# A change to a kernel

A Trainium2 kernel in raw Bass. Each change is traced through the code before it is run; then its result is given, and at the end why.

## The inputs

From the reference program:

~~~python
kernel_name = 'mk_xattn_ffn_d2_seqx_r4_8a31a8'
~~~

The reference program's inputs, by name, type and shape:

~~~text
x: float32 [16, 256, 256]
ctx_768: float32 [16, 256, 192]
mask_BxS_bk0: bool [16, 256]
L0_xattn_q_w: float32 [256, 256]
L0_xattn_q_b: float32 [256]
L0_xattn_kv_w: float32 [192, 512]
L0_xattn_kv_b: float32 [512]
L0_xattn_proj_w: float32 [256, 256]
L0_xattn_proj_b: float32 [256]
L0_ffn_w_gate: float32 [704, 256]
L0_ffn_w_up: float32 [704, 256]
L0_ffn_w_down: float32 [256, 704]
L1_xattn_Wq: float32 [256, 256]
L1_xattn_Wkv: float32 [512, 192]
L1_ffn_ternary_weight: int32 [256, 256]
L1_ffn_bias: float32 [256]
L1_ffn_act_scale: float32 []
~~~

## The kernel

This version passes the check below. Parts that the changes do not touch are left out, as marked.

~~~python
from contextlib import ExitStack
import concourse.bass as bass
from concourse import mybir
F32 = mybir.dt.float32
F16 = mybir.dt.float16
I32 = mybir.dt.int32
U8 = mybir.dt.uint8
ALU = mybir.AluOpType
ACT = mybir.ActivationFunctionType
AX_X = mybir.AxisListType.X
P = 128
B, N, C = 16, 256, 256
CC = 192
H, D = 16, 16
I = 704
BLK = 16
T = N // P
KC = C // P
CK = CC // 2
IC = 6
IP = IC * P
# ... lines 22 to 24 left out
MROW = 96
MSC = 64.0
SCALE = float(D) ** -0.5
EPS = 1e-5
WS = 64.0
HS = 16.0
# ... lines 31 to 38 stand in the diff
def fp4_quantize(nc, step, need, src, blocks, sc, f0, f1, r16, hi, lo, gain):
    n = blocks
    amax, scale, inv, t1, sh, scaled, sh16, sl16 = [c[:, 0:n] for c in sc]
    wide = lambda a: a.rearrange("p (b k) -> p b k", k=BLK)
    rep = lambda a: a.unsqueeze(2).to_broadcast([P, n, BLK])
    vec = nc.vector
    s_amax = step(vec.tensor_reduce(amax, wide(src), AX_X, ALU.max, apply_absolute_value=True))
    need(s_amax)
    s_scale = step(vec.tensor_scalar(scale, amax, 1.0 / 6.0, 1e-12, ALU.mult, ALU.max))
    need(s_scale)
    s_inv = step(vec.reciprocal(inv, scale))
    s_scaled = step(vec.tensor_scalar(scaled, scale, gain, None, ALU.mult))
    need(s_inv)
    s_xn = step(vec.tensor_tensor(wide(f0), wide(src), rep(inv), ALU.mult))
    need(s_scaled)
    s_t1 = step(vec.scalar_tensor_tensor(t1, scaled, 2.0 ** 15 + 1, scaled, ALU.mult, ALU.subtract))
# ... lines 55 to 57 left out
    s_sh = step(vec.scalar_tensor_tensor(sh, scaled, 2.0 ** 15 + 1, t1, ALU.mult, ALU.subtract))
    need(s_abs)
    s_t = step(vec.tensor_scalar(f1, f1, 2.0 ** 22, 1.5 * 2.0 ** 22, ALU.mult, ALU.max))
    need(s_sh)
    s_sl16 = step(vec.tensor_tensor(sl16, scaled, sh, ALU.subtract))
    s_sh16 = step(vec.tensor_copy(sh16, sh))
    need(s_t)
    s_sum = step(vec.scalar_tensor_tensor(f0, f0, 1.0 - 2.0 ** -22, f1, ALU.mult, ALU.add))
    need(s_sum)
    s_grid = step(vec.tensor_tensor(r16, f0, f1, ALU.subtract))
# ... lines 68 to 71 left out
def two_layers(nc, x, ctx_768, mask, q_w, q_b, kv_w, kv_b, proj_w, proj_b, w_gate, w_up, w_down,
               wq1, wkv1, wt, bias1, act_scale, out):
    q_dram = [nc.dram_tensor(f"q{l}_parts", [2, H, D, N], F16, kind="Internal").ap() for l in (0, 1)]
    k_dram = [nc.dram_tensor(f"k{l}_parts", [2, H, D, N], F16, kind="Internal").ap() for l in (0, 1)]
    mask = mask.bitcast(U8)
    with ExitStack() as ctx:
        sems = {}
        def sem(name):
            if name not in sems:
                sems[name] = ctx.enter_context(nc.semaphore(name))
            return sems[name]
        def sb(name, shape, dt=F32, stack=ctx):
            return stack.enter_context(nc.sbuf_tensor(name, shape, dt))
        banks = ctx.enter_context(nc.psum_tensor("banks", [P, 8, 512], F32))
        bank = lambda n: banks[:, n, :]
# ... lines 87 to 93 left out
        w_gu = sb("w_gu", [P, 2, KC, 2 * I], F16)
        w_dn = sb("w_dn", [P, 2, IC, C], F16)
        w_t = sb("w_t", [P, KC, C], F16)
# ... lines 97 to 102 left out
        k_parts = [sb(f"k_parts{l}", [P, 2, 2, N], F16) for l in (0, 1)]
        x_in = sb("x_in", [P, T, C])
        c_in = sb("c_in", [P, T, CC])
        ctxT = sb("ctxT", [CK + 1, 2, 2, N], F16)
        stacks = [[sb(f"{a}_stack{l}", [P, H, N], F16) for a in "qk"] for l in (0, 1)]
        v_aug = [sb(f"v_aug{l}", [P, T, H, HB]) for l in (0, 1)]
        v1_next = sb("v1_next", [P, T, C])
        xb = sb("xb", [P, T, C])
        x1 = sb("x1", [P, T, C])
        x2 = sb("x2", [P, T, C])
        oT = sb("oT", [P, 4, N])
        hid = sb("hid", [P, T, I])
        hq = sb("hq", [P, T, 2, IP], F16)
        qsc = [sb(f"qsc{n}", [P, 96]) for n in range(6)]
        qsc += [sb(f"qsc16_{n}", [P, 96], F16) for n in range(2)]
        PER = {"x_loaded": 16, "c_loaded": 16, "m_loaded": 16, "scores_ready": 32, "max_taken": 32,
               "sT_filled": 32, "probs_ready": 32, "pv_done": 8, "o_bank_read": 4,
               "hq_ready": 2, "hid_ready": 4, "o0_rsum": 2, "o1_rsum": 2, "x3_ready": 2, "out_stored": 16, "dve_chain": 40}
        for n in range(SHARED):
            PER[f"misc_filled{n}"] = PER[f"misc_read{n}"] = len(MISC) // SHARED
# ... lines 123 to 134 stand in the diff
            nat_q0 = sb("nat_q0", [P, KC, C], F32, own)
            nat_pj = sb("nat_pj", [P, KC, C], F32, own)
            nat_q1 = sb("nat_q1", [P, KC, C], F32, own)
            nat_kv0 = sb("nat_kv0", [CK + 1, 2, 2 * C], F32, own)
            nat_kv1 = sb("nat_kv1", [P, 4, CC], F32, own)
            nat_gu = [sb(f"nat_gu{n}", [P, IC, C], F32, own) for n in (0, 1)]
# ... lines 141 to 143 left out
            g0 = sb("setup_f0", [P, IC * C], F32, own)
            g1 = sb("setup_f1", [P, IC * C], F32, own)
            g16 = sb("setup_r", [P, IC * C], F16, own)
            parts = sb("setup_parts", [P, 2, IC * C], F16, own)
# ... lines 148 to 151 left out
            def _(sp):
                for name, n in PER.items():
                    sp.sem_inc(sem(name), n)
                sp.wait_ge(sem("nat_zeroed"), 4)
                for name, dst, src in (
                    ("gu0", nat_gu[0][:, 0:IC - 1, :], w_gate[0:whole, :].rearrange("(c p) n -> p c n", p=P)),
                    ("gu0", nat_gu[0][0:I - whole, IC - 1, :], w_gate[whole:I, :]),
                    ("gu1", nat_gu[1][:, 0:IC - 1, :], w_up[0:whole, :].rearrange("(c p) n -> p c n", p=P)),
                    ("gu1", nat_gu[1][0:I - whole, IC - 1, :], w_up[whole:I, :]),
# ... lines 161 to 171 left out
                ):
                    sp.dma_start(dst, src).then_inc(sem("nat_" + name), 16)
# ... lines 174 to 186 left out
            def _(pool):
                nc.gpsimd.memset(nat_gu[0][:, IC - 1, :], 0.0).then_inc(sem("nat_zeroed"), 1)
                nc.gpsimd.memset(nat_gu[1][:, IC - 1, :], 0.0).then_inc(sem("nat_zeroed"), 1)
# ... lines 190 to 219 left out
            def _(dve):
# ... lines 221 to 229 left out
                def split(w, nat):
                    link(nc.vector.tensor_copy(w[:, 0, :, :], nat))
                    nc.vector.tensor_tensor(w[:, 1, :, :], nat, w[:, 0, :, :], ALU.subtract)
# ... lines 233 to 241 left out
                for n, (w, rows, lo_too) in enumerate(((w_q1, P, True), (w_kv1, CK, True),
                                                       (w_kv1, CK, True), (w_t, P, False))):
                    dve.wait_ge(sem("tr32_ready"), n + 1)
                    if n == 0 or n == 3:
                        src = bank(n).rearrange("p (c m) -> p c m", c=KC)
                        hi, lo = (w[:, 0, :, :], w[:, 1, :, :]) if lo_too else (w[:, :, :], None)
                    else:
                        src = banks[0:CK, n, :]
# ... lines 250 to 253 left out
                for n in range(3):
                    src = nat_gu[n][:, :, :].rearrange("p c n -> p (c n)") if n < 2 else \
                        nat_dn[:, :, :].rearrange("p c n -> p (c n)")
                    dve.wait_ge(sem("nat_dn") if n == 2 else sem(f"nat_gu{n}"), 16 if n == 2 else 32)
                    fp4_quantize(nc, step, need, src, IC * C // BLK, qsc, g0[:, :], g1[:, :], g16[:, :],
                                 parts[:, 0, :], parts[:, 1, :], WS).then_inc(sem("parts_ready"), 1)
# ... lines 260 to 271 left out
            def _(pe):
                pe.wait_ge(sem("ident_ready"), 2)
                pe.wait_ge(sem("nat_q1"), 16)
                for c in range(KC):
                    for o in range(KC):
                        last = nc.tensor.transpose(bank(0)[:, c * C + o * P:c * C + (o + 1) * P],
# ... lines 278 to 286 left out
                for c in range(KC):
                    for o in range(KC):
                        last = nc.tensor.transpose(bank(3)[:, c * C + o * P:c * C + (o + 1) * P],
                                                   nat_tf[:, o, c * P:(c + 1) * P], ident[:, :])
                last.then_inc(sem("tr32_ready"), 1)
                for n in range(3):
                    pe.wait_ge(sem("parts_ready"), n + 1)
                    for p in range(2):
                        for k in range(2):
                            t16 = bank(4 + (n * 4 + p * 2 + k) % 4).bitcast(F16)
                            for c in range(IC):
                                at = (c * KC + k) * P if n < 2 else (k * IC + c) * P
                                last = nc.tensor.transpose(t16[:, c * P:(c + 1) * P],
                                                           parts[:, p, at:at + P], ident16[:, :])
                            last.then_inc(sem("tr16_ready"), 1)
        m_in = sb("m_in", [P, T], U8)
        m_f = sb("m_f", [P, T])
        p_y = sb("p_y", [P, T, C])
# ... lines 305 to 312 stand in the diff
        o_nT = sb("o_nT", [P, 2, KC, N], F16)
        f_y = sb("f_y", [P, T, C])
        f_q = sb("f_q", [P, 2, T, C], F16)
        f_qT = sb("f_qT", [P, 2, KC, N], F16)
        silu = sb("silu", [P, 2, GC])
        full = {n: sb(f"full_{n}", [P, 2, N]) for n in ("K1", "CT", "PX", "PK", "PQ", "OX", "QX", "Q1")}
        f0 = sb("f0", [P, I])
        f1 = sb("f1", [P, I])
        r16 = sb("r16", [P, I], F16)
        hqT = sb("hqT", [P, 2, IC, N], F16)
        q_y = sb("q_y", [P, T, C])
        q_yT = sb("q_yT", [P, 2, KC, N], F16)
        x3 = sb("x3", [P, T, C])
        x3b = sb("x3b", [P, T, C])
        l_y = sb("l_y", [P, T, C])
        l_x = sb("l_x", [P, T, C], F16)
        l_xT = sb("l_xT", [P, KC, N], F16)
        res = sb("res", [P, T, C])
        stats = {s: sb(f"stats_{s}", [P, T, 6]) for s in "PFQL"}
        mean_var = {s: sb(f"mean_var_{s}", [P, T, 2]) for s in "PFQL"}
# ... lines 333 to 336 left out
        def ready(eng, name, i, k=None):
            per = PER[name]
            eng.wait_ge(sem(name), i * per + (per if k is None else k))
            if eng is nc.sync:
                settle(eng)
        def before(eng, name, i):
            eng.wait_ge(sem(name), i * PER[name])
            if eng is nc.sync:
                settle(eng)
        def settle(eng):
            eng.sem_inc(sem("settled"), 1)
        def bank_of(name):
            return 5 + MISC.index(name) % SHARED
        def wait_free(eng, name, i):
            at = MISC.index(name)
            ready(eng, f"misc_read{at % SHARED}", i, at // SHARED)
        def filled(ins, name):
            ins.then_inc(sem(f"misc_filled{MISC.index(name) % SHARED}"), 1)
        def wait_filled(eng, name, i):
            at = MISC.index(name)
            ready(eng, f"misc_filled{at % SHARED}", i, at // SHARED + 1)
        def read(ins, name):
            ins.then_inc(sem(f"misc_read{MISC.index(name) % SHARED}"), 1)
        def wait_read(eng, name, i):
            at = MISC.index(name)
            ready(eng, f"misc_read{at % SHARED}", i, at // SHARED + 1)
# ... lines 363 to 365 left out
        def _(sp):
            def store_parts(which, l):
                parts, dram = (q_parts, q_dram) if which == "q" else (k_parts, k_dram)
                sp.dma_start(dram[l].rearrange("c (m h) d t -> (h d) c m t", m=2),
                             parts[l][:, :, :, :]).then_inc(sem(f"{which}_stored{l}"), 16)
            def fill_stack(which, l):
                dram, dst = (q_dram, 0) if which == "q" else (k_dram, 1)
                for s in range(4):
# ... lines 374 to 383 stand in the diff
                fill_stack("k", 1)
                before(sp, "m_f_ready", i)
                before(sp, "Q_rstd_m", i)
                with nc.allow_non_contiguous_dma(reason="256 bytes"):
                    sp.dma_start(m_in[:, :], mask[((i + B - 3) & (B - 1)), :].rearrange("(t p) -> p t", p=P)
                                 ).then_inc(sem("m_loaded"), 16)
                ready(sp, "k_stack1", i)
                before(sp, "k_part_lo1", i)
                store_parts("k", 1)
# ... lines 393 to 404 stand in the diff
                sp.dma_start(out[((i + B - 4) & (B - 1)), :, :].rearrange("(t p) c -> p t c", p=P),
                             res[:, :, :]).then_inc(sem("out_stored"), 16)
                ready(sp, "q_part_lo1", i)
                before(sp, "q_stack1", i)
# ... lines 409 to 426 stand in the diff
                sp.wait_ge(sem(f"q_stored{l}"), 16 * (PASSES + 1))
        @block.tensor
        def _(pe):
            def transpose32(name, src, rows, i):
                wait_free(pe, name, i)
                for c in range(2):
                    for t in range(T):
                        last = nc.tensor.transpose(
                            banks[0:rows, bank_of(name), c * N + t * P:c * N + (t + 1) * P],
                            src[:, t, c * rows:(c + 1) * rows], ident[:, :])
                filled(last, name)
            def transpose16(name, srcs, rows, i):
                wait_free(pe, name, i)
                t16 = bank(bank_of(name)).bitcast(F16)
                for n, s in enumerate(srcs):
                    last = nc.tensor.transpose(t16[0:rows, n * P:(n + 1) * P], s, ident16[:, :])
                filled(last, name)
            def product(dst, a, b, chunks):
                terms = [(p_a, p_b, c) for c in chunks for p_a, p_b in ((0, 0), (1, 0), (0, 1))]
                for n, (p_a, p_b, c) in enumerate(terms):
                    last = nc.tensor.matmul(dst, a(p_a, c), b(p_b, c), start=(n == 0), stop=(n == len(terms) - 1))
                return last
            def features(name, w, xT, rows, i):
                wait_free(pe, name, i)
                for m in range(2):
                    last = product(bank(bank_of(name))[:, m * N:(m + 1) * N],
# ... lines 453 to 455 left out
            def tokens(name, xT, w, rows, at, i):
                wait_free(pe, name, i)
                for t in range(T):
                    last = product(bank(bank_of(name))[:, t * C:(t + 1) * C],
                                   lambda p, c: xT[0:rows[c], p, c, t * P:(t + 1) * P],
                                   lambda p, c: w[0:rows[c], p, c, at:at + C], range(len(rows)))
                filled(last, name)
            def scores(l, n, i):
                t, pair = n % T, n // T
                at = MAXIMA.index((l, n))
                ready(pe, "max_taken", i, at - 1)
                for k in range(2):
                    h = 2 * pair + k
                    last = nc.tensor.matmul(bank(at % 2)[:, k * N:(k + 1) * N],
                                            stacks[l][0][0:MROW, h, t * P:(t + 1) * P],
                                            stacks[l][1][0:MROW, h, :], start=True, stop=True)
                last.then_inc(sem("scores_ready"), 1)
            def scores_t(l, h, i):
                ready(pe, "probs_ready", i, l * H + h - 1)
                for c in range(T):
                    last = nc.tensor.matmul(bank(2 + h % 2)[:, c * N:(c + 1) * N],
                                            stacks[l][1][0:MROW + 2, h, c * P:(c + 1) * P],
                                            stacks[l][0][0:MROW + 2, h, :], start=True, stop=True)
                last.then_inc(sem("sT_filled"), 1)
            def values(l, g, c, i):
                if c == 0:
                    ready(pe, "probs_ready", i, l * H + 4 * g + 4)
                    if g % 2 == 0:
                        ready(pe, "o_bank_read", i, 2 * l + g // 2)
                for j in range(4):
                    h = 4 * g + j
                    last = nc.tensor.matmul(bank(O_BANK)[j * HB:(j + 1) * HB, (g % 2) * N:(g % 2 + 1) * N],
                                            v_aug[l][:, c, h, :], probs[:, h % 8, c * N:(c + 1) * N],
# ... lines 489 to 498 stand in the diff
                wait_free(pe, name, i)
                for g in range(4):
                    last = nc.tensor.transpose(bank(bank_of(name))[:, g * P:(g + 1) * P],
                                               oT[:, g, t * P:(t + 1) * P], ident[:, :])
                filled(last, name)
            def hidden_t(t, i):
                for p in range(2):
                    transpose16(f"HT{t}" + "hl"[p], [hq[:, t, p, c * P:(c + 1) * P] for c in range(IC)], P, i)
            def gate_up(t, c, i):
                for name, off in ((f"G{t}{c}", 0), (f"U{t}{c}", I)):
                    wait_free(pe, name, i)
                    last = product(bank(bank_of(name))[:, 0:GC],
# ... lines 511 to 523 stand in the diff
                ready(pe, "P_y", i)
                transpose32("PX", p_y, P, i)
                before(pe, "o_bank_read", i)
# ... lines 527 to 540 stand in the diff
                o_rows("OT0", 0, i)
                o_rows("OT1", 1, i)
                ready(pe, "hq_ready", i, 2)
                hidden_t(1, i)
# ... lines 545 to 551 stand in the diff
                wait_free(pe, "LF", i)
                for t in range(T):
                    for c in range(KC):
                        last = nc.tensor.matmul(bank(bank_of("LF"))[:, t * C:(t + 1) * C],
                                                l_xT[:, c, t * P:(t + 1) * P],
                                                w_t[:, c, :], start=(c == 0), stop=(c == KC - 1))
                filled(last, "LF")
                ready(pe, "o_nT_lo", i)
                tokens("PJ", o_nT, w_pj, (P, P), 0, i)
                ready(pe, "k_stack0", i)
                ready(pe, "q_stack0", i)
                for n in range(4):
# ... lines 564 to 570 stand in the diff
                features("K1", w_kv1, ctxT, (CK, CK), i)
# ... lines 572 to 597 stand in the diff
            def exp(l, g, i):
                for h in range(4 * g, 4 * g + 4):
                    at = l * H + h
                    ready(act, "sT_filled", i, at + 1)
                    if h % 4 == 0:
                        ready(act, "pv_done", i, l * 4 + g - 1)
                    nc.scalar.activation(probs[:, h % 8, :], bank(2 + h % 2), ACT.Exp, scale=SCALE
                                         ).then_inc(sem("probs_ready"), 1)
            def copy_o(l, half, i):
                wait_filled(act, "OT1" if l else "RO1", i)
                ready(act, "pv_done", i, 4 * l + 2 * half + 2)
                nc.scalar.activation(oT[:, 2 * half:2 * half + 2, :],
                                     bank(O_BANK).rearrange("p (g n) -> p g n", g=2), ACT.Copy
                                     ).then_inc(sem("o_bank_read"), 1)
            def halves(name, rows=P):
                return banks[0:rows, bank_of(name), :].rearrange("p (c n) -> p c n", c=2)
            def hi_and_full(name, hi, rows, i):
                wait_filled(act, name, i)
                nc.scalar.activation(hi, halves(name, rows), ACT.Copy)
                read(nc.scalar.activation(full[name][0:rows, :, :], halves(name, rows), ACT.Copy), name)
# ... lines 618 to 623 stand in the diff
                           lambda b: b[:, 0:IP].rearrange("p (c n) -> p c n", c=IC), i)
            def silu_of(t, c, i):
                ready(act, "hid_ready", i, 2 * t + c - 1)
                wait_filled(act, f"G{t}{c}", i)
                read(nc.scalar.activation(silu[:, c, :], bank(bank_of(f"G{t}{c}"))[:, 0:GC], ACT.Silu,
                                          scale=1.0 / WS), f"G{t}{c}")
            with act.Fori(1, PASSES + 1) as i:
                wait_filled(act, "V1", i)
                ready(act, "v_aug1_ready", i)
                read(nc.scalar.activation(v1_next[:, :, :], halves("V1"), ACT.Copy), "V1")
                exp(0, 0, i)
# ... lines 635 to 644 stand in the diff
                    for m in range(2):
# ... lines 646 to 653 stand in the diff
                                          bank(bank_of("PV")).rearrange("p (t h d) -> p t h d", t=T, h=H),
                                          ACT.Copy), "PV")
                hidden_T(1, i)
                hi_and_full("OX", o_nT[:, 0, :, :], P, i)
                copy16("XI", l_xT[:, :, :].rearrange("p c n -> p (c n)"), lambda b: b[:, 0:KC * N], i)
                hi_and_full("QX", q_yT[:, 0, :, :], P, i)
                before(act, "q_stored1", i)
                hi_and_full("Q1", q_parts[1][:, 0, :, :], P, i)
# ... lines 662 to 678 stand in the diff
            def norm(s, dst, i, factor=None):
                x_ = {"P": x_in, "F": x1, "Q": x2, "L": x3}[s]
                ready(pool, f"{s}_mv", i)
                settle(pool)
                nc.gpsimd.tensor_scalar(var_eps[s][:, :], mean_var[s][:, :, 1], EPS, None, ALU.add
                                        ).then_inc(sem(f"{s}_ve"), 1)
                nc.gpsimd.tensor_scalar(neg_mean[s][:, :], mean_var[s][:, :, 0], -1.0, None, ALU.mult
                                        ).then_inc(sem(f"{s}_nm"), 1)
                ready(pool, f"{s}_ve", i)
                nc.gpsimd.tensor_tensor(rstd[s][:, :], var_eps[s][:, :], minus_half[:, :], ALU.pow
                                        ).then_inc(sem(f"{s}_rstd"), 1)
                ready(pool, f"{s}_rstd", i)
                r = rstd[s]
                if factor is not None:
                    r = rstd_m[s]
                    nc.gpsimd.tensor_tensor(r[:, :], rstd[s][:, :], factor, ALU.mult
                                            ).then_inc(sem(f"{s}_rstd_m"), 1)
                    ready(pool, f"{s}_rstd_m", i)
                ready(pool, f"{s}_nm", i)
                settle(pool)
                for t in range(T):
                    nc.gpsimd.tensor_scalar(dst[:, t, :], x_[:, t, :], neg_mean[s][:, t:t + 1], r[:, t:t + 1],
                                            ALU.add, ALU.mult).then_inc(sem(f"{s}_y"), 1)
            def lo_of(name, lo, hi, rows, ready_name, i):
                wait_read(pool, name, i)
# ... lines 704 to 715 stand in the diff
                wait_read(pool, "RO1", i)
                for t in range(T):
                    nc.gpsimd.tensor_tensor(x3[:, t, :], x2[:, t, :], o_n[:, t, :], ALU.add
                                            ).then_inc(sem("x3_ready"), 1)
                lo_of("PQ", q_parts[0][:, 1, :, :], q_parts[0][:, 0, :, :], P, "q_part_lo0", i)
                norm("L", l_y, i, asc_inv[:, 0:1].to_broadcast([P, T]))
                lo_of("OX", o_nT[:, 1, :, :], o_nT[:, 0, :, :], P, "o_nT_lo", i)
                for t in range(T):
                    ins = nc.gpsimd.tensor_tensor(x3b[:, t, :], x3[:, t, :], b1[:, :], ALU.add)
                ins.then_inc(sem("x3b_ready"), 1)
                ready(pool, "m_loaded", i)
                settle(pool)
                nc.gpsimd.tensor_copy(m_f[:, :], m_in[:, :]).then_inc(sem("m_f_ready"), 1)
                ready(pool, "m_f_ready", i)
                norm("Q", q_y, i, m_f[:, :])
                norm("F", f_y, i)
                lo_of("QX", q_yT[:, 1, :, :], q_yT[:, 0, :, :], P, "q_yT_lo", i)
                for t in range(T):
                    ins = nc.gpsimd.tensor_tensor(xb[:, t, :], x_in[:, t, :], pb[:, :], ALU.add)
                ins.then_inc(sem("xb_ready"), 1)
                lo_of("Q1", q_parts[1][:, 1, :, :], q_parts[1][:, 0, :, :], P, "q_part_lo1", i)
                lo_of("K1", k_parts[1][:, 1, :, :], k_parts[1][:, 0, :, :], P, "k_part_lo1", i)
# ... lines 738 to 750 stand in the diff
                ready(dve, "scores_ready", i, at + 1)
# ... lines 752 to 765 stand in the diff
                nc.vector.reciprocal(rsum[:, t, :], o[:, :, D]).then_inc(sem(f"o{l}_rsum"), 1)
                ready(dve, f"o{l}_rsum", i, t + 1)
                read(nc.vector.tensor_tensor(o_n[:, t, :].rearrange("p (h d) -> p h d", h=H), o[:, :, 0:D],
                                             rsum[:, t, :].unsqueeze(2).to_broadcast([P, H, D]), ALU.mult), name)
            def hidden(t, c, i):
                wait_read(dve, f"G{t}{c}", i)
                wait_filled(dve, f"U{t}{c}", i)
                ins = nc.vector.scalar_tensor_tensor(hid[:, t, c * GC:(c + 1) * GC],
                                                     bank(bank_of(f"U{t}{c}"))[:, 0:GC], 1.0 / WS,
                                                     silu[:, c, :], ALU.mult, ALU.mult)
                read(ins, f"U{t}{c}")
                wait_read(dve, f"U{t}{c}", i)
                dve.sem_inc(sem("hid_ready"), 1)
            with dve.Fori(1, PASSES + 1) as i:
# ... lines 780 to 782 left out
                    return chain[0]
                def need(n):
                    ready(dve, "dve_chain", i, n)
                def quantize_hidden(t):
# ... lines 787 to 811 stand in the diff
                read(nc.vector.scalar_tensor_tensor(
                    res[:, :, :].rearrange("p t c -> p (t c)"), bank(bank_of("LF")), asc[:, 0:1],
                    x3b[:, :, :].rearrange("p t c -> p (t c)"), ALU.mult, ALU.add), "LF")
                wait_filled(dve, "PJ", i)
# ... lines 816 to 837 stand in the diff
        "L1_xattn_Wkv", "L1_ffn_ternary_weight", "L1_ffn_bias", "L1_ffn_act_scale"]
def kernel(**inputs):
    import numpy as _np
    import concourse.bacc as _bacc
# ... lines 842 to 853 left out
    args.append(nc.dram_tensor("out_0", (B, N, C), F32, kind="ExternalOutput").ap())
# ... lines 855 to 857 left out
~~~

## The check

Each version is built for the chip and then run in the instruction-level simulator with its race detector on. The run must end, and the outputs must be finite and agree with the reference within bounds. A version can fail by a data race, a semaphore race, a deadlock, NaN or inf, wrong values, a read of memory that it has not written, or a refusal by the build. The simulator fills memory that was never written with NaN and refuses most reads of bytes that still belong to an earlier tile.

## Change 1, to the kernel above

~~~diff
--- before.py
+++ after.py
@@ -31,8 +31,8 @@
 LAG = 3
 PASSES = B + LAG
 MAGIC = 1.5 * 2.0 ** 23
-MISC = """V1 CT PX RO0 RO1 PK PQ HT0h HT0l PV OT0 OT1 HT1h HT1l OX DN XI LF PJ QX Q1 K1 FT
-          G00 U00 G01 U01 G10 U10 G11 U11 QM PM""".split()
+MISC = """V1 CT PX RO0 RO1 HT0h HT0l PK DN0 PQ PV OT0 OT1 HT1h HT1l OX DN1 XI LF PJ QX Q1 K1 FT
+          G00 U00 PMa G01 U01 G10 U10 G11 U11 QMa QMb PMb""".split()
 SHARED = 3
 MAXIMA = [(0, n) for n in range(8)] + [(1, n) for n in range(16)] + [(0, n) for n in range(8, 16)]
 assert len(MISC) % SHARED == 0
@@ -123,12 +123,14 @@
         for l in (0, 1):
             PER[f"q_stored{l}"] = PER[f"k_stored{l}"] = 16
             PER[f"q_stack{l}"] = PER[f"k_stack{l}"] = 64
-            PER[f"m_stack{l}"] = 32
+            for f in "ab":
+                PER[f"m_stack{l}{f}"] = 32
+                PER[f"m_part_hi{l}{f}"] = PER[f"m_parts_ready{l}{f}"] = 1
         for s in "PFQL":
             PER[f"{s}_stats"] = PER[f"{s}_mv"] = PER[f"{s}_y"] = 2
             PER[f"{s}_nm"] = PER[f"{s}_ve"] = PER[f"{s}_rstd"] = 1
         once = ("ctxT_lo k_part_lo1 p_yT_lo k_part_lo0 q_part_lo0 o_nT_lo f_q_ready l_x_ready m_f_ready "
-                "m_part_hi0 m_part_hi1 m_parts_ready0 m_parts_ready1 v_aug1_ready x3b_ready xb_ready "
+                "v_aug1_ready x3b_ready xb_ready "
                 "Q_rstd_m L_rstd_m q_yT_lo q_part_lo1")
         PER.update((name, 1) for name in once.split())
         with ExitStack() as own:
@@ -305,8 +307,8 @@
         p_yT = sb("p_yT", [P, 2, KC, N], F16)
         q_parts = [sb(f"q_parts{l}", [P, 2, 2, N], F16) for l in (0, 1)]
         negmax = [sb(f"negmax{l}", [P, T, H]) for l in (0, 1)]
-        m_parts = [sb(f"m_parts{l}", [P, T, 2, H], F16) for l in (0, 1)]
-        m_T = [sb(f"m_T{l}", [2 * H, N], F16) for l in (0, 1)]
+        m_parts = [[sb(f"m_parts{l}{f}", [P, T, 2, H // 2], F16) for f in "ab"] for l in (0, 1)]
+        m_T = [[sb(f"m_T{l}{f}", [H, N], F16) for f in "ab"] for l in (0, 1)]
         probs = sb("probs", [P, 8, T * N])
         rsum = sb("rsum", [P, T, H])
         o_n = sb("o_n", [P, T, C])
@@ -374,10 +376,12 @@
                     c = s // 2 if which == "q" else s % 2
                     sp.dma_start(stacks[l][dst][s * D:(s + 1) * D, :, :],
                                  dram[l][c].rearrange("h d t -> d h t")).then_inc(sem(f"{which}_stack{l}"), 16)
-            def load_max(l):
+            def load_max(l, f):
+                heads = slice("ab".index(f) * H // 2, ("ab".index(f) + 1) * H // 2)
                 for c in range(2):
-                    sp.dma_start(stacks[l][0][MROW + c:MROW + c + 1, :, :],
-                                 m_T[l][c * H:(c + 1) * H, :]).then_inc(sem(f"m_stack{l}"), 16)
+                    sp.dma_start(stacks[l][0][MROW + c:MROW + c + 1, heads, :],
+                                 m_T[l]["ab".index(f)][c * H // 2:(c + 1) * H // 2, :]
+                                 ).then_inc(sem(f"m_stack{l}{f}"), 16)
             with sp.Fori(1, PASSES + 1) as i:
                 before(sp, "pv_done", i)
                 before(sp, "k_stored1", i)
@@ -393,12 +397,12 @@
                 ready(sp, "k_part_lo0", i)
                 before(sp, "k_stack0", i)
                 store_parts("k", 0)
+                ready(sp, "q_part_lo0", i)
+                before(sp, "q_stack0", i)
+                store_parts("q", 0)
                 ready(sp, "k_stored0", i)
                 ready(sp, "pv_done", i, 4)
                 fill_stack("k", 0)
-                ready(sp, "q_part_lo0", i)
-                before(sp, "q_stack0", i)
-                store_parts("q", 0)
                 ready(sp, "q_stored0", i)
                 fill_stack("q", 0)
                 wait_read(sp, "LF", i)
@@ -409,18 +413,19 @@
                 store_parts("q", 1)
                 ready(sp, "q_stored1", i)
                 fill_stack("q", 1)
+                wait_read(sp, "PMa", i)
+                load_max(0, "a")
                 ready(sp, "xb_ready", i)
                 sp.dma_start(x_in[:, :, :], x[(i & (B - 1)), :, :].rearrange("(t p) c -> p t c", p=P)
                              ).then_inc(sem("x_loaded"), 16)
                 sp.dma_start(c_in[:, :, :], ctx_768[(i & (B - 1)), :, :].rearrange("(t p) c -> p t c", p=P)
                              ).then_inc(sem("c_loaded"), 16)
-                wait_read(sp, "QM", i)
-                load_max(1)
-                wait_read(sp, "PM", i)
-                load_max(0)
+                for l, f in ((1, "a"), (1, "b"), (0, "b")):
+                    wait_read(sp, "PQ"[l] + "M" + f, i)
+                    load_max(l, f)
             sp.wait_ge(sem("x_loaded"), 16 * (PASSES + 2))
             sp.wait_ge(sem("c_loaded"), 16 * (PASSES + 2))
-            sp.wait_ge(sem("m_stack0"), PER["m_stack0"] * (PASSES + 1))
+            sp.wait_ge(sem("m_stack0b"), PER["m_stack0b"] * (PASSES + 1))
             sp.wait_ge(sem("out_stored"), 16 * (PASSES + 1))
             for l in (0, 1):
                 sp.wait_ge(sem(f"k_stored{l}"), 16 * (PASSES + 1))
@@ -489,10 +494,12 @@
                                             start=(c == 0), stop=(c == T - 1), skip_group_check=True)
                 if c == T - 1:
                     last.then_inc(sem("pv_done"), 1)
-            def attend(l, g, i):
+            def attend(l, g, i, maxima_of=()):
                 for j in range(4):
                     if g < 4:
                         scores_t(l, 4 * g + j, i)
+                    if j < len(maxima_of):
+                        scores(*maxima_of[j], i)
                     if g > 0 and j in (1, 2):
                         values(l, g - 1, j - 1, i)
             def o_rows(name, t, i):
@@ -511,13 +518,21 @@
                                    lambda p, k: f_qT[:, p, k, t * P:(t + 1) * P],
                                    lambda p, k: w_gu[:, p, k, off + c * GC:off + (c + 1) * GC], range(KC))
                     filled(last, name)
-            def max_t(name, l, i):
-                ready(pe, f"m_parts_ready{l}", i)
-                transpose16(name, [m_parts[l][:, t, :, :].rearrange("p c h -> p (c h)") for t in range(T)],
-                            2 * H, i)
+            def max_t(l, f, i):
+                ready(pe, f"m_parts_ready{l}{f}", i)
+                transpose16("PQ"[l] + "M" + f,
+                            [m_parts[l]["ab".index(f)][:, t, :, :].rearrange("p c h -> p (c h)")
+                             for t in range(T)], H, i)
+            def down(t, i):
+                name = f"DN{t}"
+                wait_free(pe, name, i)
+                filled(product(bank(bank_of(name))[:, 0:C],
+                               lambda p, c: hqT[:, p, c, t * P:(t + 1) * P],
+                               lambda p, c: w_dn[:, p, c, :], range(IC)), name)
             with pe.Fori(1, PASSES + 1) as i:
                 tokens("V1", ctxT, w_kv1, (CK, CK), C, i)
-                before(pe, "m_stack0", i)
+                before(pe, "m_stack0a", i)
+                before(pe, "m_stack0b", i)
                 attend(0, 0, i)
                 ready(pe, "c_loaded", i)
                 transpose32("CT", c_in, CK, i)
@@ -527,14 +542,16 @@
                 o_rows("RO0", 0, i)
                 o_rows("RO1", 1, i)
                 attend(0, 1, i)
+                ready(pe, "hq_ready", i, 1)
+                hidden_t(0, i)
+                attend(0, 2, i)
                 ready(pe, "ctxT_lo", i)
                 features("PK", w_kv0, ctxT, (CK + 1, CK), i)
-                attend(0, 2, i)
+                attend(0, 3, i)
+                wait_read(pe, "HT0l", i)
+                down(0, i)
                 ready(pe, "p_yT_lo", i)
                 features("PQ", w_q0, p_yT, (P, P), i)
-                attend(0, 3, i)
-                ready(pe, "hq_ready", i, 1)
-                hidden_t(0, i)
                 attend(0, 4, i)
                 tokens("PV", ctxT, w_kv0, (CK + 1, CK), C, i)
                 ready(pe, "o_bank_read", i, 2)
@@ -545,7 +562,7 @@
                 wait_read(pe, "OT1", i)
                 transpose32("OX", o_n, P, i)
                 wait_read(pe, "HT1l", i)
-                tokens("DN", hqT, w_dn, (P,) * IC, 0, i)
+                down(1, i)
                 ready(pe, "l_x_ready", i)
                 transpose16("XI", [l_x[:, t, c * P:(c + 1) * P] for c in range(KC) for t in range(T)], P, i)
                 wait_read(pe, "XI", i)
@@ -564,7 +581,7 @@
                     scores(0, n, i)
                 ready(pe, "Q_y", i)
                 transpose32("QX", q_y, P, i)
-                for n in range(4, 8):
+                for n in range(4, 6):
                     scores(0, n, i)
                 ready(pe, "q_yT_lo", i)
                 features("Q1", w_q1, q_yT, (P, P), i)
@@ -572,26 +589,32 @@
                 ready(pe, "f_q_ready", i)
                 transpose16("FT", [f_q[:, p, t, c * P:(c + 1) * P] for p in range(2) for c in range(KC)
                                    for t in range(T)], P, i)
+                for n in range(6, 8):
+                    scores(0, n, i)
                 wait_read(pe, "FT", i)
                 ready(pe, "k_stack1", i)
                 for k in range(4):
                     gate_up(k // 2, k % 2, i)
                     if k == 0:
+                        max_t(0, "a", i)
                         ready(pe, "q_stack1", i)
-                    for n in range(4 * k, 4 * k + 4):
+                    for n in range(2 * k, 2 * k + 2):
                         scores(1, n, i)
                 for n in range(8, 12):
+                    scores(1, n, i)
+                    if n == 9:
+                        max_t(1, "a", i)
+                ready(pe, "m_stack1a", i)
+                ready(pe, "v_aug1_ready", i)
+                attend(1, 0, i, [(1, n) for n in range(12, 16)])
+                attend(1, 1, i, [(0, n) for n in range(8, 12)])
+                max_t(1, "b", i)
+                for n in range(12, 14):
                     scores(0, n, i)
-                max_t("QM", 1, i)
-                for n in range(12, 16):
-                    scores(0, n, i)
-                ready(pe, "m_stack1", i)
-                ready(pe, "v_aug1_ready", i)
-                attend(1, 0, i)
-                attend(1, 1, i)
-                max_t("PM", 0, i)
-                attend(1, 2, i)
+                ready(pe, "m_stack1b", i)
+                attend(1, 2, i, [(0, n) for n in range(14, 16)])
                 attend(1, 3, i)
+                max_t(0, "b", i)
                 attend(1, 4, i)
         @block.scalar
         def _(act):
@@ -618,6 +641,9 @@
             def copy16(name, dst, src, i):
                 wait_filled(act, name, i)
                 read(nc.scalar.activation(dst, src(bank(bank_of(name)).bitcast(F16)), ACT.Copy), name)
+            def copy_max(l, f, i):
+                before(act, f"m_stack{l}{f}", i)
+                copy16("PQ"[l] + "M" + f, m_T[l]["ab".index(f)][:, :], lambda b: b[0:H, 0:N], i)
             def hidden_T(t, i):
                 for p in range(2):
                     copy16(f"HT{t}" + "hl"[p], hqT[:, p, :, t * P:(t + 1) * P],
@@ -635,10 +661,12 @@
                 hi_and_full("CT", ctxT[0:CK, 0, :, :], CK, i)
                 hi_and_full("PX", p_yT[:, 0, :, :], P, i)
                 exp(0, 1, i)
+                hidden_T(0, i)
+                exp(0, 2, i)
+                copy_o(0, 0, i)
                 before(act, "k_stored0", i)
                 hi_and_full("PK", k_parts[0][:, 0, :, :], P, i)
-                exp(0, 2, i)
-                copy_o(0, 0, i)
+                exp(0, 3, i)
                 before(act, "q_stored0", i)
                 wait_filled(act, "PQ", i)
                 for dst in (q_parts[0][:, 0, :, :], full["PQ"]):
@@ -646,8 +674,6 @@
                         ins = nc.scalar.activation(dst[:, m, :], bank(bank_of("PQ"))[:, m * N:(m + 1) * N],
                                                    ACT.Identity, bias=qb[:, m:m + 1])
                 read(ins, "PQ")
-                exp(0, 3, i)
-                hidden_T(0, i)
                 copy_o(0, 1, i)
                 wait_filled(act, "PV", i)
                 read(nc.scalar.activation(v_aug[0][:, :, :, 0:D],
@@ -662,17 +688,19 @@
                 ready(act, "k_stored1", i)
                 hi_and_full("K1", k_parts[1][:, 0, :, :], P, i)
                 copy16("FT", f_qT[:, :, :, :].rearrange("p a c n -> p (a c n)"), lambda b: b, i)
-                for k in range(4):
-                    silu_of(k // 2, k % 2, i)
-                before(act, "m_stack1", i)
-                copy16("QM", m_T[1][:, :], lambda b: b[0:2 * H, 0:N], i)
+                silu_of(0, 0, i)
+                copy_max(0, "a", i)
+                silu_of(0, 1, i)
+                silu_of(1, 0, i)
+                silu_of(1, 1, i)
+                copy_max(1, "a", i)
                 exp(1, 0, i)
                 exp(1, 1, i)
-                before(act, "m_stack0", i)
-                copy16("PM", m_T[0][:, :], lambda b: b[0:2 * H, 0:N], i)
+                copy_max(1, "b", i)
                 exp(1, 2, i)
                 copy_o(1, 0, i)
                 exp(1, 3, i)
+                copy_max(0, "b", i)
                 copy_o(1, 1, i)
         @block.gpsimd
         def _(pool):
@@ -704,12 +732,12 @@
                 nc.gpsimd.tensor_tensor(lo, full[name][0:rows, :, :], hi, ALU.subtract
                                         ).then_inc(sem(ready_name), 1)
             with pool.Fori(1, PASSES + 1) as i:
+                norm("P", p_y, i)
                 before(pool, "pv_done", i)
                 settle(pool)
                 nc.gpsimd.tensor_copy(v_aug[1][:, :, :, 0:D],
                                       v1_next[:, :, :].rearrange("p t (h d) -> p t h d", h=H)
                                       ).then_inc(sem("v_aug1_ready"), 1)
-                norm("P", p_y, i)
                 lo_of("CT", ctxT[0:CK, 1, :, :], ctxT[0:CK, 0, :, :], CK, "ctxT_lo", i)
                 lo_of("PX", p_yT[:, 1, :, :], p_yT[:, 0, :, :], P, "p_yT_lo", i)
                 lo_of("PK", k_parts[0][:, 1, :, :], k_parts[0][:, 0, :, :], P, "k_part_lo0", i)
@@ -738,13 +766,17 @@
         @block.vector
         def _(dve):
             chain = [0]
-            def statistics(s, src, i):
-                for t in range(T):
-                    nc.vector.bn_stats(stats[s][:, t, :], src[:, t, :]).then_inc(sem(f"{s}_stats"), 1)
-                for t in range(T):
-                    ready(dve, f"{s}_stats", i, t + 1)
-                    settle(dve)
-                    nc.vector.bn_aggr(mean_var[s][:, t, :], stats[s][:, t, :]).then_inc(sem(f"{s}_mv"), 1)
+            def statistics_of(s, src, t, i):
+                nc.vector.bn_stats(stats[s][:, t, :], src[:, t, :]).then_inc(sem(f"{s}_stats"), 1)
+                ready(dve, f"{s}_stats", i, t + 1)
+                settle(dve)
+                nc.vector.bn_aggr(mean_var[s][:, t, :], stats[s][:, t, :]).then_inc(sem(f"{s}_mv"), 1)
+            def add_down(t, i):
+                wait_filled(dve, f"DN{t}", i)
+                read(nc.vector.scalar_tensor_tensor(x2[:, t, :], bank(bank_of(f"DN{t}"))[:, 0:C],
+                                                    1.0 / (WS * HS), x1[:, t, :], ALU.mult, ALU.add), f"DN{t}")
+                wait_read(dve, f"DN{t}", i)
+                statistics_of("Q", x2, t, i)
             def maxima(l, n, i):
                 t, pair = n % T, n // T
                 at = MAXIMA.index((l, n))
@@ -752,14 +784,16 @@
                 nc.vector.tensor_reduce(negmax[l][:, t, 2 * pair:2 * pair + 2],
                                         bank(at % 2).rearrange("p (h k) -> p h k", h=2), AX_X, ALU.max,
                                         negate=True).then_inc(sem("max_taken"), 1)
-            def max_parts(l, i):
-                ready(dve, "max_taken", i, MAXIMA.index((l, 15)) + 1)
-                nc.vector.tensor_scalar(m_parts[l][:, :, 0, :], negmax[l][:, :, :], 1.0 / MSC, None, ALU.mult
-                                        ).then_inc(sem(f"m_part_hi{l}"), 1)
-                ready(dve, f"m_part_hi{l}", i)
-                nc.vector.scalar_tensor_tensor(m_parts[l][:, :, 1, :], negmax[l][:, :, :], 1.0 / MSC,
-                                               m_parts[l][:, :, 0, :], ALU.mult, ALU.subtract
-                                               ).then_inc(sem(f"m_parts_ready{l}"), 1)
+            def max_parts(l, f, i):
+                at = "ab".index(f)
+                ready(dve, "max_taken", i, MAXIMA.index((l, 8 * at + 7)) + 1)
+                parts, src = m_parts[l][at], negmax[l][:, :, at * H // 2:(at + 1) * H // 2]
+                nc.vector.tensor_scalar(parts[:, :, 0, :], src, 1.0 / MSC, None, ALU.mult
+                                        ).then_inc(sem(f"m_part_hi{l}{f}"), 1)
+                ready(dve, f"m_part_hi{l}{f}", i)
+                nc.vector.scalar_tensor_tensor(parts[:, :, 1, :], src, 1.0 / MSC, parts[:, :, 0, :],
+                                               ALU.mult, ALU.subtract
+                                               ).then_inc(sem(f"m_parts_ready{l}{f}"), 1)
             def outputs(name, t, l, i):
                 wait_filled(dve, name, i)
                 o = bank(bank_of(name)).rearrange("p (h c) -> p h c", c=HB)
@@ -787,25 +821,23 @@
                     fp4_quantize(nc, step, need, hid[:, t, :], I // BLK, qsc, f0[:, :], f1[:, :], r16[:, :],
                                  hq[:, t, 0, 0:I], hq[:, t, 1, 0:I], HS).then_inc(sem("hq_ready"), 1)
                 ready(dve, "x_loaded", i)
-                statistics("P", x_in, i)
+                for t in range(T):
+                    statistics_of("P", x_in, t, i)
                 quantize_hidden(0)
                 for t in range(T):
                     outputs(f"RO{t}", t, 1, i)
                 quantize_hidden(1)
                 ready(dve, "x3_ready", i)
-                statistics("L", x3, i)
+                for t in range(T):
+                    statistics_of("L", x3, t, i)
+                add_down(0, i)
                 for t in range(T):
                     outputs(f"OT{t}", t, 0, i)
                 ready(dve, "L_y", i)
                 need(step(nc.vector.tensor_scalar(l_y[:, :, :], l_y[:, :, :], MAGIC, -MAGIC, ALU.add, ALU.add)))
                 nc.vector.tensor_scalar(l_x[:, :, :], l_y[:, :, :], -127.0, 127.0, ALU.max, ALU.min
                                         ).then_inc(sem("l_x_ready"), 1)
-                wait_filled(dve, "DN", i)
-                read(nc.vector.scalar_tensor_tensor(
-                    x2[:, :, :].rearrange("p t c -> p (t c)"), bank(bank_of("DN")), 1.0 / (WS * HS),
-                    x1[:, :, :].rearrange("p t c -> p (t c)"), ALU.mult, ALU.add), "DN")
-                wait_read(dve, "DN", i)
-                statistics("Q", x2, i)
+                add_down(1, i)
                 wait_filled(dve, "LF", i)
                 ready(dve, "x3b_ready", i)
                 before(dve, "out_stored", i)
@@ -816,22 +848,30 @@
                 read(nc.vector.tensor_tensor(x1[:, :, :], xb[:, :, :],
                                              bank(bank_of("PJ")).rearrange("p (t c) -> p t c", t=T), ALU.add), "PJ")
                 wait_read(dve, "PJ", i)
-                statistics("F", x1, i)
-                for n in range(8):
+                for t in range(T):
+                    statistics_of("F", x1, t, i)
+                for n in range(4):
                     maxima(0, n, i)
                 ready(dve, "F_y", i)
                 fp4_quantize(nc, step, need, f_y[:, :, :].rearrange("p t c -> p (t c)"), T * C // BLK, qsc,
                              f0[:, 0:T * C], f1[:, 0:T * C], r16[:, 0:T * C],
                              f_q[:, 0, :, :].rearrange("p t c -> p (t c)"),
                              f_q[:, 1, :, :].rearrange("p t c -> p (t c)"), 1.0).then_inc(sem("f_q_ready"), 1)
+                for n in range(4, 8):
+                    maxima(0, n, i)
+                max_parts(0, "a", i)
                 for k in range(4):
-                    for n in range(4 * k, 4 * k + 4):
+                    for n in range(2 * k, 2 * k + 2):
                         maxima(1, n, i)
+                    if k == 3:
+                        max_parts(1, "a", i)
                     hidden(k // 2, k % 2, i)
-                max_parts(1, i)
+                for n in range(8, 16):
+                    maxima(1, n, i)
+                max_parts(1, "b", i)
                 for n in range(8, 16):
                     maxima(0, n, i)
-                max_parts(0, i)
+                max_parts(0, "b", i)
                 assert chain[0] == PER["dve_chain"], chain[0]
 _INS = ["x", "ctx_768", "mask_BxS_bk0", "L0_xattn_q_w", "L0_xattn_q_b", "L0_xattn_kv_w", "L0_xattn_kv_b",
         "L0_xattn_proj_w", "L0_xattn_proj_b", "L0_ffn_w_gate", "L0_ffn_w_up", "L0_ffn_w_down", "L1_xattn_Wq",
~~~

### Trace

1. Hunks in order.
- MISC is reordered: DN becomes DN0/DN1, QM/PM become QMa/QMb/PMa/PMb, and HT0 moves forward.
- PER gains m_stack, m_part_hi and m_parts_ready per layer and half.
- m_parts and m_T become four tiles each.
- load_max takes a half. SP stores q0 before filling k0 and loads PMa early. The final wait names m_stack0b only.
- PE: attend interleaves scores; max_t and down are split; order changes.
- ACT: copy_max is added; hidden_T(0), PK and PQ move.
- Pool: norm("P") moves before the v_aug[1] copy.
- DVE: statistics are per t, add_down is added, maxima and max_parts are rearranged.

2. MISC count. V1 0, CT 1, PX 2, RO0 3, RO1 4, HT0h 5, HT0l 6, PK 7, DN0 8, PQ 9, PV 10, OT0 11, OT1 12, HT1h 13, HT1l 14, OX 15, DN1 16, XI 17, LF 18, PJ 19, QX 20, Q1 21, K1 22, FT 23, G00 24, U00 25, PMa 26, G01 27, U01 28, G10 29, U10 30, G11 31, U11 32, QMa 33, QMb 34, PMb 35. That is 36, divisible by 3, so PER is 12 each. PE fills in exactly that order: hidden_t(0), PK, down(0), PQ, then PV; max_t(0,"a") after gate_up(0); QMa, QMb, PMb last.

3. Are the score banks in MAXIMA order? PE issues (0,0..3), (0,4..5), (0,6..7), (1,0..7) two per gate, (1,8..11), (1,12..15) in attend(1,0), (0,8..11) in attend(1,1), (0,12..13), then (0,14..15) in attend(1,2). DVE takes (0,0..3), (0,4..7), (1,0..7), (1,8..15), (0,8..15). Both equal MAXIMA, so `bank(at % 2)` and the counts agree.

4. Can PE and DVE block around f_q? scores(0,5) needs max_taken 4, given by maxima(0,3) before the quantizer. FT needs f_q_ready, which DVE gives without any later score. scores(0,6) needs 5, from maxima(0,4) after the quantizer. No cycle.

5. Gate section. PMa (slot 2) needs FT read by ACT; DVE makes m_parts_ready0a after scores(0,7), already issued. U01 (slot 1) needs U00 read by hidden(0,0), after maxima(1,0..1), whose scores precede gate_up(1). G10 needs PMa read: ACT runs copy_max(0,"a") straight after silu_of(0,0). U10 needs G01 read by ACT. G11 needs U01, read by hidden(0,1) after maxima(1,2..3). U11 needs G10, whose silu waits hid_ready 1. QMa needs U10 read, by hidden(1,0). scores(1,8), at 16, needs 15 taken, met at (1,6). All advance.

6. Layer 1 attention. `ready(pe, "m_stack1a", i)`: SP has passed PMa, xb_ready (before Q1's low part, hence before q_stack1) and then QMa, which ACT copies after silu_of(1,1). attend(1,1) ends at head 7, half a. QMb needs G11 read; ACT copies it after exp(1,1), whose sT tiles are all issued. m_stack1b precedes head 8. values(1,2,0) needs o_bank_read 3, given by copy_o(1,0), which waits pv_done 6 from values(1,1,1) in attend(1,2). PMb is filled after attend(1,3); ACT copies it after exp(1,3), and copy_o(1,1) waits pv_done 8 from attend(1,4). Closed.

7. Front of the pass. HT0l (slot 0) needs RO0 read by DVE after quantize_hidden(0). PK needs RO1 read. ACT does exp(0,1), hidden_T(0), exp(0,2), copy_o(0,0), PK. copy_o(0,0) wants pv_done 2 from values(0,1,1) in attend(0,2), issued before PK. values(0,2,0) wants o_bank_read 1: met. PQ is issued before attend(0,4) and copy_o(0,1) follows it on ACT. OT0 (slot 2) needs DN0 read; DVE's add_down(0) waits x3_ready, which pool gives after PK's low part and RO1, both issued earlier. No cycle.

8. Early x2 write in add_down(0): who still reads old x2[:,0,:]? Pool's `x3 ... x2[:, t, :]` does, and DVE waits x3_ready at 2 first. The previous norm("Q") is earlier on pool, and its waited Q_y feeds PE. mean_var Q is covered the same way through the Q_ve/Q_nm waits. x2's read-after-write on DVE is held by `wait_read(dve, f"DN{t}", i)`, and bn_aggr waits Q_stats t+1. x1 is rewritten only after add_down(1).

9. down(t) reads hqT of one t after `wait_read(pe, "HT0l", i)`; ACT reads HT0h first. Each group writes 256 fp32 columns in one bank with its own start flag, and DVE reads after filled. hqT's overwrite next pass follows a fresh HT0h fill, behind the older matmuls on PE.

10. norm("P") before `before(pool, "pv_done", i)`: could p_y be overwritten while PE transposes it? Pool's lo_of("PX") in pass i-1 waited for PX to be read, so the transposes were done. Does ACT's wait on v_aug1_ready close a loop? norm P needs P_mv, and DVE needs x_loaded from the previous pass; no ACT instruction of this pass is needed. v_aug[1] itself still follows pv_done.

11. New tiles. A transpose of [128, 16] gives 16 rows, and b[0:16, 0:256] fills m_T [16, 256]. load_max takes rows c*8..c*8+8 into row 96+c, heads 0:8 or 8:16. Half a covers n 0..7, pairs 0..3, heads 0..7; max_parts waits 8, 16, 24 and 32. "PQ"[0] is P, "PQ"[1] is Q. m_T reuse waits on its own m_stack. The load into stacks[0] row 96 follows PMa read, after this pass's attend(0,*); scores touch rows 0:96 only. PE waits both m_stack0a and m_stack0b next pass. Growth is 1024 B per partition; the tiles of the main phase, those left out of the print included, sum to about 194 KB of about 208 KiB, so there is room.

12. SP reorder. q_part_lo0 needs PQ, which does not depend on fill k0; q_dram reuse is held by q_stack0. k0 filling still waits k_stored0 and pv_done 4.

13. The tail: only `sem("m_stack0b")` is waited. The last pass's m_stack0a DMAs (two, 32) have no later waiter. The Trainium skill (DMA page) says DMAs on one queue are not ordered, so 0b does not imply 0a. Is anything harmed? Nothing reads or writes those stack rows or m_T[0][0] afterwards, and the loads are issued long before the end. Only a semaphore clear at kernel end could meet it, and the printed code shows none.

14. Count of dve_chain: three quantizer calls and one l_y step are unchanged, so 40 holds.

15. Weighing: no cycle, overlap or wrong index was found. The riskiest new access is add_down(0)'s early x2 write, closed by `ready(dve, "x3_ready", i)`. The residual doubt is the unwaited final m_stack0a. The forecast is a pass.

Verdict before the run: it passes the check (chance of passing: 81 in 100).

### Result

The version failed with a semaphore race.

~~~text
SemaphoreRace: The program ends on core 0 but no engine of the core is ordered after these semaphore increments. Wait for each on core 0 before the program ends (a plain Pool drain also waits for Pool's own DMAs):
  semaphore $126 m_stack0a: SP (I-586) (incremented it to 624), SP (I-587) (incremented it to 640)
~~~

## Trying a fix

Step 13 found it: the increments to 624 and 640 by I-586 and I-587 on semaphore $126 are the last pass's two `m_stack0a` loads. A repair must wait for 640, 32 * (PASSES + 1), on SP before the end, beside `m_stack0b`.

~~~diff
--- before.py
+++ after.py
@@ -426,4 +426,5 @@
             sp.wait_ge(sem("x_loaded"), 16 * (PASSES + 2))
             sp.wait_ge(sem("c_loaded"), 16 * (PASSES + 2))
+            sp.wait_ge(sem("m_stack0a"), PER["m_stack0a"] * (PASSES + 1))
             sp.wait_ge(sem("m_stack0b"), PER["m_stack0b"] * (PASSES + 1))
             sp.wait_ge(sem("out_stored"), 16 * (PASSES + 1))
~~~

The setup adds 32 and nineteen passes add 32 each, so the wait for 640 is reached and covers both named DMAs. It sits after the loop, so it can close no cycle and needs no space. `m_stack1a` and `m_stack1b` are waited for by PE in the last pass already. The remaining risk is a fault, such as wrong values, that the end-of-program report hid; that seems small. Chance of passing: 93 in 100.

The patched version passed the check.

The run confirms that the missing tail wait was the only fault this check found; the patched version was not run on a chip. The patch cures it: SP now really waits for both last `m_stack0a` loads before the program ends, and it blocks only after the loop. The change's early `load_max(0, "a")` and its overlap in the loop stay whole. The same wait at another engine's tail would serve equally.

## Why change 1 failed

The rule comes from the message: each DMA increment must be ordered before the program ends. Before the change, one tail wait on `m_stack0` covered layer 0's last two increments, one from each of the two loads of `load_max(0)`. The change kept that wait for half b alone.

No output needs those rows after pass 19. On a chip the harm would be a transfer or increment landing after the end; the runs shown do not settle whether one could.

The trace in hindsight. Step 13 reached the exact place: "The last pass's m_stack0a DMAs (two, 32) have no later waiter". It also cited correctly that 0b does not imply 0a. It then asked whether a byte was touched later, and set the fact aside with "Only a semaphore clear at kernel end could meet it". The assumption was that an increment nobody consumes is harmless.

The printed tail argued otherwise. Before the change it waits for the x and c loads at `PASSES + 2`, and for `m_stack0` and the out, q and k stores at `PASSES + 1`. The old `m_stack0` wait served no reader after the loop either, so it was there to drain the last loads. Splitting that semaphore in two required a tail wait on each half.

Step 15 carried the point only as residual doubt. Step 11 gives a total of about 194 KB without showing its terms; the runs did not object, but the figure was not established on the page.

To carry over. When a change adds a DMA semaphore or splits one into several, compute each new semaphore's final value and find a wait that reaches it, inside the loop or at the tail. The absence of later readers does not cover it, and a wait on a sibling need not.
